# Start-up and one-hot plane schedule reworked: second table pack split on the tensor engine, planes moved between Vector and Scalar

A Trainium2 kernel in raw Bass, reviewed for correctness before it was run.

## The reference

~~~python
import numpy as np
import jax
import jax.numpy as jnp
def _softmax(x, axis=-1):
    return jax.nn.softmax(x, axis=axis)
def _gelu(x):
    return jax.nn.gelu(x, approximate=True)
def _silu(x):
    return jax.nn.silu(x)
def _sigmoid(x):
    return jax.nn.sigmoid(x)
def _layernorm(x, axis=-1, eps=1e-05):
    m = jnp.mean(x, axis=axis, keepdims=True)
    v = jnp.var(x, axis=axis, keepdims=True)
    return (x - m) / jnp.sqrt(v + eps)
def _scatter_add(tgt, idx, src, axis=0):
    return tgt.at[idx].add(src)
def _segment_sum(src, seg, n):
    return jax.ops.segment_sum(src, seg, n)
kernel_name = 'mk_dlrm_tower_d1_rec_r8_2d8ee4'
def setup_inputs(seed: int=0):
    np.random.seed(seed)
    _w = jnp.asarray
    def _rec_inputs():
        import jax
        import jax.numpy as jnp
        _tk = jax.random.key(seed)
        dense_ctx = jax.random.normal(jax.random.fold_in(_tk, 190), (2048, 16), jnp.float32)
        ids = jnp.stack([jax.random.randint(jax.random.fold_in(_tk, 200 + f), (2048,), 0, v, jnp.int32) for f, v in enumerate([12500, 1250, 1250, 125000, 1000, 1250, 12500, 1000, 12500, 125000, 1000, 12500, 1250, 1000, 125000, 1000])], axis=1)
        tbl_0 = 0.05 * jax.random.normal(jax.random.fold_in(_tk, 500 + 0), (12500, 16), jnp.float32)
        tbl_1 = 0.05 * jax.random.normal(jax.random.fold_in(_tk, 500 + 1), (1250, 16), jnp.float32)
        tbl_2 = 0.05 * jax.random.normal(jax.random.fold_in(_tk, 500 + 2), (1250, 16), jnp.float32)
        tbl_3 = 0.05 * jax.random.normal(jax.random.fold_in(_tk, 500 + 3), (125000, 16), jnp.float32)
        tbl_4 = 0.05 * jax.random.normal(jax.random.fold_in(_tk, 500 + 4), (1000, 16), jnp.float32)
        tbl_5 = 0.05 * jax.random.normal(jax.random.fold_in(_tk, 500 + 5), (1250, 16), jnp.float32)
        tbl_6 = 0.05 * jax.random.normal(jax.random.fold_in(_tk, 500 + 6), (12500, 16), jnp.float32)
        tbl_7 = 0.05 * jax.random.normal(jax.random.fold_in(_tk, 500 + 7), (1000, 16), jnp.float32)
        tbl_8 = 0.05 * jax.random.normal(jax.random.fold_in(_tk, 500 + 8), (12500, 16), jnp.float32)
        tbl_9 = 0.05 * jax.random.normal(jax.random.fold_in(_tk, 500 + 9), (125000, 16), jnp.float32)
        tbl_10 = 0.05 * jax.random.normal(jax.random.fold_in(_tk, 500 + 10), (1000, 16), jnp.float32)
        tbl_11 = 0.05 * jax.random.normal(jax.random.fold_in(_tk, 500 + 11), (12500, 16), jnp.float32)
        tbl_12 = 0.05 * jax.random.normal(jax.random.fold_in(_tk, 500 + 12), (1250, 16), jnp.float32)
        tbl_13 = 0.05 * jax.random.normal(jax.random.fold_in(_tk, 500 + 13), (1000, 16), jnp.float32)
        tbl_14 = 0.05 * jax.random.normal(jax.random.fold_in(_tk, 500 + 14), (125000, 16), jnp.float32)
        tbl_15 = 0.05 * jax.random.normal(jax.random.fold_in(_tk, 500 + 15), (1000, 16), jnp.float32)
        _rk = jax.random.fold_in(_tk, 7)
        r_x0 = -0.000233584 + 0.999828 * jax.random.normal(jax.random.fold_in(_rk, 101), (2048, 39, 16), jnp.float32)
        W_top1 = 0.0606339 * jax.random.normal(jax.random.fold_in(_tk, 801), (272, 512), jnp.float32)
        W_top2 = 0.0441942 * jax.random.normal(jax.random.fold_in(_tk, 802), (512, 256), jnp.float32)
        W_top3 = 0.0625 * jax.random.normal(jax.random.fold_in(_tk, 803), (256, 1), jnp.float32)
        b_top1 = jnp.zeros((512,), jnp.float32)
        b_top2 = jnp.zeros((256,), jnp.float32)
        return (dense_ctx, ids, tbl_0, tbl_1, tbl_2, tbl_3, tbl_4, tbl_5, tbl_6, tbl_7, tbl_8, tbl_9, tbl_10, tbl_11, tbl_12, tbl_13, tbl_14, tbl_15, r_x0, W_top1, b_top1, W_top2, b_top2, W_top3)
    dense_ctx, ids, tbl_0, tbl_1, tbl_2, tbl_3, tbl_4, tbl_5, tbl_6, tbl_7, tbl_8, tbl_9, tbl_10, tbl_11, tbl_12, tbl_13, tbl_14, tbl_15, r_x0, W_top1, b_top1, W_top2, b_top2, W_top3 = _rec_inputs()
    def _L0_rec_setup():
        import jax, jax.numpy as jnp
        import numpy as np
        B, S, F, D, K = (1024, 16, 39, 16, 16)
        key = jax.random.key(seed)
        k1, k2, k3, k4, k5 = jax.random.split(key, 5)
        xl = jax.random.normal(k1, (B, S, D), dtype=jnp.float32)
        x0 = jax.random.normal(k2, (B, F, D), dtype=jnp.float32)
        w = jnp.broadcast_to(jnp.eye(D, dtype=jnp.float32), (K, D, D)) + 0.02 * jax.random.normal(k3, (K, D, D), dtype=jnp.float32)
        alpha = jnp.ones((S * F, K), dtype=jnp.float32) + 0.02 * jax.random.normal(k4, (S * F, K), dtype=jnp.float32)
        hv = jnp.ones((K, D, 1), dtype=jnp.float32) + 0.02 * jax.random.normal(k5, (K, D, 1), dtype=jnp.float32)
        return {'xl': xl, 'x0': x0, 'w': w, 'alpha': alpha, 'hv': hv}
    _L0_rec_all = _L0_rec_setup()
    _L0_rec_in = {k: v for k, v in _L0_rec_all.items() if k in ('w', 'alpha', 'hv')}
    del _L0_rec_all
    return {'dense_ctx': dense_ctx, 'ids': ids, 'tbl_0': tbl_0, 'tbl_1': tbl_1, 'tbl_2': tbl_2, 'tbl_3': tbl_3, 'tbl_4': tbl_4, 'tbl_5': tbl_5, 'tbl_6': tbl_6, 'tbl_7': tbl_7, 'tbl_8': tbl_8, 'tbl_9': tbl_9, 'tbl_10': tbl_10, 'tbl_11': tbl_11, 'tbl_12': tbl_12, 'tbl_13': tbl_13, 'tbl_14': tbl_14, 'tbl_15': tbl_15, 'r_x0': r_x0, 'W_top1': W_top1, 'b_top1': b_top1, 'W_top2': W_top2, 'b_top2': b_top2, 'W_top3': W_top3, 'L0_rec_w': _L0_rec_in['w'], 'L0_rec_alpha': _L0_rec_in['alpha'], 'L0_rec_hv': _L0_rec_in['hv']}
def reference(dense_ctx, ids, tbl_0, tbl_1, tbl_2, tbl_3, tbl_4, tbl_5, tbl_6, tbl_7, tbl_8, tbl_9, tbl_10, tbl_11, tbl_12, tbl_13, tbl_14, tbl_15, r_x0, W_top1, b_top1, W_top2, b_top2, W_top3, L0_rec_w, L0_rec_alpha, L0_rec_hv):
    import jax
    import jax.numpy as jnp
    def _L0_rec_ref(xl, x0, w, alpha, hv):
        import jax, jax.numpy as jnp
        import numpy as np
        B, S, F, D, K = (1024, 16, 39, 16, 16)
        b, s, d = xl.shape
        f = x0.shape[1]
        A = jnp.repeat(x0, s, axis=1)
        Bm = jnp.repeat(xl, f, axis=2).reshape(b, s * f, d)
        out = jnp.einsum('bnh,bnd,nk,khd,kd->bkh', A, Bm, alpha, w, hv[..., 0])
        return out
    e = jnp.stack([tbl_0[ids[:, 0]], tbl_1[ids[:, 1]], tbl_2[ids[:, 2]], tbl_3[ids[:, 3]], tbl_4[ids[:, 4]], tbl_5[ids[:, 5]], tbl_6[ids[:, 6]], tbl_7[ids[:, 7]], tbl_8[ids[:, 8]], tbl_9[ids[:, 9]], tbl_10[ids[:, 10]], tbl_11[ids[:, 11]], tbl_12[ids[:, 12]], tbl_13[ids[:, 13]], tbl_14[ids[:, 14]], tbl_15[ids[:, 15]]], axis=1)
    z = _L0_rec_ref(e, r_x0, L0_rec_w, L0_rec_alpha, L0_rec_hv)
    z = z.reshape(z.shape[0], -1)
    h = jnp.concatenate([z, dense_ctx], axis=1)
    h = jnp.maximum(h @ W_top1 + b_top1, 0.0)
    h = jnp.maximum(h @ W_top2 + b_top2, 0.0)
    y = h @ W_top3
    return y
_drawn_inputs = setup_inputs
def setup_inputs(seed=0):
    import zlib
    import numpy as np
    out = dict(_drawn_inputs(seed))
    spreads = {'b_top1': (0.0, 0.1), 'b_top2': (0.0, 0.1)}
    factors = {}
    for name, (base, spread) in spreads.items():
        noise = np.random.default_rng([zlib.crc32(name.encode()), seed]).standard_normal(out[name].shape)
        drawn = base * np.exp(spread * noise) if base else spread * noise
        out[name] = jnp.asarray(drawn.astype(out[name].dtype))
    for name, factor in factors.items():
        out[name] = (out[name] * factor).astype(out[name].dtype)
    return out
~~~

## The kernel before

This version passed the check below.

Parts that the change does not touch are left out, as marked.

~~~python
from contextlib import ExitStack
import concourse.bass as bass
from concourse import mybir
B, F, S, D, K = 2048, 39, 16, 16, 16
P = 128
HB = 256
NH = B // HB
CH = 2 * HB
NCH = B // CH
UNITS = 2 * ((F + 7) // 8)
BT = CH // P
NT = B // P
FT = (F + 7) // 8
HP = D // 2
QH = HP // 2
CW = 8
ZW = 2 * K
H1, H2 = 512, 256
VOCAB = [12500, 1250, 1250, 125000, 1000, 1250, 12500, 1000, 12500, 125000, 1000, 12500, 1250, 1000, 125000, 1000]
TP = 125
HOT = [4, 1, 2, 5, 12, 7, 10, 13, 15]
N_FIRST = 4
KT = {f: VOCAB[f] // TP for f in HOT}
KT_AT = {f: sum(KT[g] for g in HOT[:n]) for n, f in enumerate(HOT)}
KT_ALL = sum(KT.values())
PACKS = [HOT[:N_FIRST], HOT[N_FIRST:]]
TABLE_LOADS = [[(0, 112), (112, TP)], [(0, TP)]]
PACK_K = [sum(KT[f] for f in pack) for pack in PACKS]
G = 2
GROUP = {f: KT[f] // G for f in HOT}
KINDS = [[4, 7, 10, 13, 15], [1, 2, 5, 12]]
PLACES = [GROUP[fs[0]] for fs in KINDS]
OF_KIND = slice(HOT.index(KINDS[1][0]), HOT.index(KINDS[1][-1]) + 1)
assert HOT[OF_KIND] == KINDS[1] and all(GROUP[f] == PLACES[kind] for kind in range(2) for f in KINDS[kind])
MASK_ORDER = KINDS[0] + KINDS[1]
MASK_AT = {f: sum(GROUP[g] for g in MASK_ORDER[:n]) for n, f in enumerate(MASK_ORDER)}
N_MASK = sum(GROUP.values())
N_PLACES = max(PLACES)
SIZES = [(0, len(HOT), -G), (0, len(HOT), -1)]
ROUND = float(3 << 22)
# ... lines 41 to 49 left out
FRONT_FILLS = [[[1, 2], [4]], [[5]], [[7, 10, 13]], [[12], [15]]]
HALF_FILLS = [[[4, 7, 10, 13]], [[15], [1, 2]], [[5, 12]]]
FILLS = [(_n, _runs) for _n in range(8) for _runs in (FRONT_FILLS if _n == 0 else HALF_FILLS)]
FIRST_FILLS = {_n: 0 if _n == 0 else len(FRONT_FILLS) + (_n - 1) * len(HALF_FILLS) for _n in range(9)}
# ... lines 54 to 64 left out
UH = FT
UNIT_OF = [0, 1, 4, 2, 3]
FILL_OF = [0, 0, 1, 2, 2]
FILL_STEPS = [[0, 1], [2], [3, 4]]
FILL_BLOCKS = [[0, 1], [4], [2, 3]]
X_TILES = 3
STEP_TILE = [0, 0, 1, 2, 2]
LAST_STEP = [1, 2, 4]
TILE_LOADS = [1, 2, 1]
TILE_ROWS = [32, 16, 32]
TILE_AT = [0, 64, 32]
X_ROWS = sum(TILE_ROWS)
NX = 5
NPROD = 4
Y_TILES, QT = 4, 32
GATHERED = [[[f for f in fs if f not in HOT] for fs in ([0, 1, 2, 3, 4, 5, 6], [13, 14, 15], [7, 8, 9, 10, 11, 12])] for n in range(NH)]
FILL_PACK = [max([p for p, pack in enumerate(PACKS[:2]) for f in pack if f < top]) for top in (7, 16, 16)]
# ... lines 82 to 90 left out
WINDOWS = _windows()
def window_start(f):
    base, inner = WINDOWS[f // 8]
    return base + 13 * (f % 8 // 2) + inner * (f % 2)
EC = max(window_start(f) for f in range(8 * FT)) + CW
assert max(window_start(f) for f in range(16)) + CW <= 7 * D and min(window_start(f) for f in range(32, F)) >= 13 * D
AT_IDENT, AT_H_MASK, AT_K_MASK, AT_ROW = 0, P, 3 * P, 3 * P + K
N_ROW = len(SIZES)
N_CONSTS = AT_ROW + N_ROW
IDS = NH * len(HOT)
STEPS = UH * NH
BEFORE = -1
PLANE_STEPS = {1: [BEFORE, BEFORE], 2: [4, 4], 3: [7, 8], **{n: [UH * (n - 1) - 4, UH * (n - 1) - 3] for n in range(4, NH)}}
PICK_STEPS = {1: [BEFORE, 2, 3], 2: [5, 5, 6], 3: [9, 10, 11], **{n: [UH * (n - 1) - 2, UH * (n - 1) - 1, UH * (n - 1)] for n in range(4, NH)}}
KEEP_STEPS = {1: [1, 2, 3], 2: [5, 6, 7], 3: [9, 10, 11], **{n: [UH * (n - 1) - 1, UH * (n - 1), UH * (n - 1) + 1] for n in range(4, NH)}}
PLANES, PICKS, KEEPS = {}, {}, {}
for _n in range(1, NH):
    for _g in range(G):
        PLANES.setdefault(PLANE_STEPS[_n][_g], []).append((_n, _g))
    for _i in range(3):
        PICKS.setdefault(PICK_STEPS[_n][_i], []).append(FIRST_FILLS[_n] + _i)
        KEEPS.setdefault(KEEP_STEPS[_n][_i], []).append(FIRST_FILLS[_n] + _i)
ACT_PLANES = 1
def planes_by(n):
    return G * (min(n, ACT_PLANES - 1) + 2) + max(n - ACT_PLANES + 1, 0)
def act_planes_by(n):
    return max(n - ACT_PLANES + 1, 0)
def kept_at(n, p):
    return 2 * p + 2 if n == 0 else FIRST_FILLS[n + 1]
PE_IDS = 1
JOBS = {BEFORE: [("ids", 0, j) for j in range(0, len(HOT), 2)]}
FIRST_JOBS = N_FIRST // 2
for _n in range(NH):
    for _t, _job in [(0, ("l1", _n, 0)), (1, ("l1", _n, 1)), (2, ("l2", _n, 0)), (4, ("l2", _n, 1)), (5, ("l3", _n, 0))][:4 + _n % 2]:
        JOBS.setdefault(min(UH * (_n + 1) + _t, STEPS), []).append(_job)
for _s in range(UH, STEPS + 1):
    JOBS.get(_s, []).sort(key=lambda job: job[1])
ALL_JOBS = [job for s in sorted(JOBS) for job in JOBS[s]]
JOB_AT = {job: n for n, job in enumerate(ALL_JOBS)}
def last_ids(n):
    return max(JOB_AT[job] for job in JOB_AT if job[:2] == ("ids", n))
CONTRACTS = {2: [0, 1], 3: [2], 4: [3], 5: [4]}
# ... lines 133 to 135 left out
GATHERS_AFTER = [-1, 1, 2]
def x0_loads(tile):
    return sum(TILE_LOADS[was % X_TILES] for was in range(tile % NX, tile + 1, NX))
CB = 8
CW1, CX = H1 // CB, B // CB
def program(nc, t):
    fp32, bf16, fp16, i32 = mybir.dt.float32, mybir.dt.bfloat16, mybir.dt.float16, mybir.dt.int32
    ALU, ACT = mybir.AluOpType, mybir.ActivationFunctionType
    AX = mybir.AxisListType
    ctx = ExitStack()
    with ctx:
        def sb(name, shape, dt):
            return ctx.enter_context(nc.sbuf_tensor(name, shape, dt))
        def sem(name):
            return ctx.enter_context(nc.semaphore(name))
        banks = [ctx.enter_context(nc.psum_tensor(f"bank{n}", [P, 512], fp32)) for n in range(8)]
# ... lines 152 to 190 left out
        spare = prod[:].rearrange("p a c -> p (a c)")
        n_win = FT * D // 2 * P // 2
        at_win = 2 * HP * HB
        windows_c = spare[:, at_win:at_win + n_win].bitcast(bf16).rearrange("p (g d c) -> p g d c", g=FT, d=D // 2)
        assert at_win + n_win <= NPROD * HP * HB
        def upper(of):
            return of[:].rearrange("p k d -> p (k d)").bitcast(bf16).rearrange("p (k d h) -> p k d h", d=D, h=2)[:, :, :, 1]
        parts = [upper(table), upper(rest), low[:]]
        zeros = sb("zeros", [P, 512], bf16)
        tower = sb("tower", [P, 12 * HB], fp32)
        h1 = tower[:, 0:4 * HB].rearrange("p (a c) -> p a c", a=H1 // P)
        h2 = tower[:, 4 * HB:8 * HB].rearrange("p (a c) -> p a c", a=H2 // P)
        z_t = tower[:, 8 * HB:12 * HB].rearrange("p (n a c) -> p n a c", n=2, a=2)
        ab_t = tower[:, 0:2 * FT * P].rearrange("p (s m) -> p s m", s=2)
        ctx_x = sb("ctx_x", [32 + D, B], fp32)
        ctx_w = sb("ctx_w", [32 + D, H1], fp32)
# ... lines 207 to 238 left out
        in_x0 = [sem(f"in_x0_{slot}") for slot in range(NX)]
        gathered = [[sem(f"gathered_{n}_{j}") for j in range(3)] for n in range(NH)]
        y_stored = [sem(f"y_stored_{n}") for n in range(2)]
        warm_set = sem("warm_set")
        ids_cast = sem("ids_cast")
        padded = sem("padded")
        v_made = sem("v_made")
        v_spread = sem("v_spread")
        alpha_split = sem("alpha_split")
        alpha_rest = sem("alpha_rest")
        rest_made = [sem(f"rest_made_{p}") for p in range(2)]
        low_made = [sem(f"low_made_{p}") for p in range(2)]
        zeros_set = sem("zeros_set")
        ab_summed = sem("ab_summed")
        alpha_cleared = sem("alpha_cleared")
        ab_t_kept = sem("ab_t_kept")
        m_summed = sem("m_summed")
        m_kept = sem("m_kept")
        hot_made = sem("hot_made")
# ... lines 258 to 268 left out
        t_filled = sem("t_filled")
        t_emptied = sem("t_emptied")
        N_CTX_LOADS = 4
        block = ctx.enter_context(nc.Block())
        ab_bank = [win_bank[1], win_bank[1], win_bank[2], win_bank[2], win_bank[2]]
        M_SUMS = [([0, 1], z_bank), ([4], win_bank[1]), ([2, 3], win_bank[2])]
        ab_at, in_bank = [0, P, 0, P, 2 * P], [2, 2, 5, 5, 5]
        def fill_at(n, j):
            return 3 * n + j
        def pack_slice(p):
            return slice(KT_AT[PACKS[p][0]], KT_AT[PACKS[p][0]] + PACK_K[p])
        ids_rows = t["ids_half"].rearrange("f (n b) -> (f n) b", n=NH)[0:IDS, :].rearrange("(n f) b -> n f b", n=NH)
        @block.sync
        def _(sp):
            def load_x0(tile):
                n, j = divmod(tile, X_TILES)
                row = n * X_ROWS + TILE_AT[j]
                if tile >= NX:
                    was_n, was_j = divmod(tile - NX, X_TILES)
                    sp.wait_ge(prod_made, was_n * UH + LAST_STEP[was_j] + 1)
                loads = TILE_LOADS[j]
                for i in range(loads):
                    sp.dma_start(x0[i:P:loads, tile % NX, :], t["x0"][row:row + TILE_ROWS[j], :].unsqueeze(1).to_broadcast(
                        [TILE_ROWS[j], P // (TILE_ROWS[j] * loads), HP * HB])).then_inc(in_x0[tile % NX], 16)
            def load_table(p):
                for f in PACKS[p]:
                    rows = t[f"tbl_{f}"].rearrange("(r k) d -> r (k d)", r=TP)
                    for lo, hi in TABLE_LOADS[p]:
                        sp.dma_start(table[lo:hi, KT_AT[f]:KT_AT[f] + KT[f], :].rearrange("r k d -> r (k d)"), rows[lo:hi, :]
                                     ).then_inc(in_table[p], 16)
            def load_ids(n):
                if n >= 2:
                    sp.wait_ge(hot_made, planes_by(n - 2))
                    if n - 2 >= ACT_PLANES:
                        sp.wait_ge(apart_made, act_planes_by(n - 2))
                sp.dma_start(ids_b[:, n % 2, :, :].rearrange("p f b -> p (f b)"), ids_rows[n].rearrange("f b -> (f b)").unsqueeze(0)
                             .to_broadcast([P, len(HOT) * HB])).then_inc(in_ids_b[n], 16)
            def load_ctx():
                rows = t["w1_ctx"].rearrange("(r a) c -> r a c", a=CB)
                for at in (0, 32):
                    sp.dma_start(ctx_x[at:at + D, :].rearrange("r (a c) -> r a c", a=CB), rows[:, :, CW1:]).then_inc(in_ctx, 16)
                    sp.dma_start(ctx_w[at:at + D, :].rearrange("r (a c) -> r a c", a=CB), rows[:, :, 0:CW1]).then_inc(in_ctx, 16)
            def store_y(pair):
                sp.wait_ge(t_emptied, JOB_AT["l3", 2 * pair + 1, 0] + 1)
                sp.dma_start(t["out"][2 * pair:2 * pair + 2].rearrange("h (q b) -> (h q) b", q=Y_TILES // 2), y_rows[0:P:QT, pair % 2, :]
                             ).then_inc(y_stored[pair % 2], 16)
            ids = t["ids"].rearrange("(t p) f -> p t f", p=P)
            sp.dma_start(ids_all[:, 0:2, :], ids[:, 0:2, :]).then_inc(in_ids_0, 16)
            load_table(0)
            sp.dma_start(h8_mask[:], t["consts"][:, AT_H_MASK:AT_H_MASK + 2]).then_inc(in_h8, 16)
            sp.dma_start(w_hv[:], t["w_hv"].rearrange("(a p) h -> p a h", p=P)).then_inc(in_w_hv, 16)
            sp.wait_ge(ids_cast, 1)
            sp.dma_start(ids_rows[1], ids_half[1:IDS:NH, :]).then_inc(ids_stored[0], 16)
            load_table(1)
            sp.dma_start(ids_all[:, 2:, :], ids[:, 2:, :]).then_inc(in_ids, 16)
            sp.wait_ge(ids_stored[0], 16)
            load_ids(1)
            load_x0(0)
            sp.dma_start(h4_mask[:], t["consts"][0:P:2, AT_H_MASK:AT_H_MASK + 2].unsqueeze(0).to_broadcast([2, P // 2, 2])).then_inc(in_h4, 16)
            for n in range(2, NH):
                sp.dma_start(ids_rows[n], ids_half[n:IDS:NH, :]).then_inc(ids_stored[1], 16)
            sp.wait_ge(gathered[0][0], 16 * 2 * len(GATHERED[0][0]))
            load_x0(1)
            sp.wait_ge(gathered[0][1], 16 * 2 * len(GATHERED[0][1]))
            load_x0(2)
            sp.wait_ge(gathered[0][2], 16 * 2 * len(GATHERED[0][2]))
            sp.dma_start(b_w3[:], t["b_w3"]).then_inc(in_b_w3, 16)
            sp.wait_ge(ids_stored[1], 16 * (NH - 2))
            load_ids(2)
            load_x0(3)
            sp.wait_ge(prod_made, 2)
            load_ctx()
            sp.dma_start(w1_z[:], t["w1_z"].rearrange("(a p) n -> p a n", p=P)).then_inc(in_w1, 16)
            sp.wait_ge(prod_made, 4)
            load_x0(4)
            sp.dma_start(w2[:], t["w2"].rearrange("(a p) n -> p a n", p=P)).then_inc(in_w2, 16)
            load_ids(3)
            for tile in range(NX, X_TILES * NH):
# ... lines 347 to 353 left out
            for n in range(2):
                sp.wait_ge(y_stored[n], 16 * NH // 4)
        @block.gpsimd
        def _(pool):
            pool.wait_ge(in_ids_0, 16)
            for n in range(NH):
                if n == 1:
                    pool.wait_ge(in_ids, 16)
                for j in range(3):
                    if UH * (n - 1) + GATHERS_AFTER[j] > 0:
                        pool.wait_ge(prod_made, UH * (n - 1) + GATHERS_AFTER[j])
                    for f in GATHERED[n][j]:
                        for tile in range(2 * n, 2 * n + 2):
                            nc.gpsimd.indirect_dma_start(
                                out=e[:, tile, f * D:(f + 1) * D], out_offset=None, in_=t[f"tbl_{f}"][:, :],
                                in_offset=bass.IndirectOffsetOnAxis(ap=ids_all[:, tile, f:f + 1], axis=0)
                            ).then_inc(gathered[n][j], 16)
        @block.vector
        def _(dve):
            def make_plane(n, g, pack=None):
                lo, hi = (0, len(HOT)) if pack is None else (N_FIRST * pack, N_FIRST if pack == 0 else len(HOT))
                if g == 0 and n >= PE_IDS:
                    dve.wait_ge(in_ids_b[n], 16)
                elif g == 0:
                    dve.wait_ge(t_emptied, FIRST_JOBS if pack == 0 else last_ids(n) + 1)
                if g == 1 and n >= ACT_PLANES:
                    return
                if g == 0 and n >= 2:
                    dve.wait_ge(rows_picked, FIRST_FILLS[n - 1])
                nc.vector.tensor_scalar(onehot[:, n % 2, g, lo:hi, :], ids_b[0:TP, n % 2, lo:hi, :],
                                        row_of[0:TP, 0:1], float(g), ALU.subtract, ALU.is_equal).then_inc(hot_made, 1)
            def mask_rows(i):
                n, fill = FILLS[i]
                dve.wait_ge(rows_picked, i + 1)
                if i in FIRST_FILLS.values() and n <= 2:
                    dve.wait_ge(mask_made, n + 1)
                if i >= 2:
                    dve.wait_ge(rows_kept, i - 1)
                at = 0
                for fs in spans(fill):
                    cols, places_in = slice(at, at + 2 * width(fs)), width(fs) // D
                    on = bass.AP(mask, 2 * n * N_MASK + MASK_AT[fs[0]], [[NT * N_MASK, P], [N_MASK, 2], [1, places_in], [0, D]])
                    made = nc.vector.tensor_tensor(masked[:, i % 2, cols].rearrange("p (t m d) -> p t m d", t=2, d=D),
                                                   o_bank[i % 2][:, cols].rearrange("p (t m d) -> p t m d", t=2, d=D), on, ALU.mult)
                    at += 2 * width(fs)
                made.then_inc(rows_masked, 1)
            def sum_rows(i):
                n, fill = FILLS[i]
                dve.wait_ge(rows_masked, i + 1)
# ... lines 403 to 414 left out
                made.then_inc(rows_kept, 1)
            def split_table(p):
                ks = pack_slice(p)
                dve.wait_ge(in_table[p], 16 * len(TABLE_LOADS[p]) * len(PACKS[p]))
                nc.vector.tensor_tensor(rest[:, ks, :], table[:, ks, :], parts[0][:, ks, :], ALU.subtract).then_inc(rest_made[p], 1)
                dve.wait_ge(rest_made[p], 1)
                nc.vector.tensor_tensor(low[:, ks, :], rest[:, ks, :], parts[1][:, ks, :], ALU.subtract).then_inc(low_made[p], 1)
            def make_inverse():
                wide_from, wide_to = OF_KIND.start * NH, OF_KIND.stop * NH
# ... lines 424 to 429 left out
            def group_ids():
# ... lines 431 to 434 left out
                nc.vector.tensor_scalar(ids_half[:], ids_q[:], ROUND, -ROUND, ALU.add, ALU.add).then_inc(ids_cast, 1)
            def make_mask(at, lo, hi):
                every = [(m, KINDS[kind], first, number, apart, sum(map(len, KINDS[:kind]))) for kind, m in enumerate(PLACES)
                         for first, number, apart in runs(KINDS[kind])]
# ... lines 439 to 442 left out
                dve.wait_ge(place_made, 3 * at + 1)
                nc.vector.tensor_scalar(id_r[:, lo:hi, :], id_q[:, lo:hi, :], ROUND, -ROUND, ALU.add, ALU.add).then_inc(place_made, 1)
                dve.wait_ge(place_made, 3 * at + 2)
                for m, fs, first, number, apart, col in every:
# ... lines 447 to 451 left out
                for kind, m in enumerate(PLACES):
                    nf = len(KINDS[kind])
                    col = kind * len(KINDS[0])
                    made = nc.vector.tensor_tensor(
                        mask[:, lo:hi, MASK_AT[KINDS[kind][0]]:MASK_AT[KINDS[kind][0]] + nf * m].rearrange("p t (f m) -> p t f m", m=m),
                        id_q[:, lo:hi, col:col + nf].unsqueeze(3).to_broadcast([P, hi - lo, nf, m]),
                        places[:, 0:m].unsqueeze(1).unsqueeze(1).to_broadcast([P, hi - lo, nf, m]), ALU.is_equal)
                made.then_inc(mask_made, 1)
            nc.vector.memset(zeros[:], 0.0).then_inc(zeros_set, 1)
            nc.vector.memset(warm[:], 0.0).then_inc(warm_set, 1)
            nc.vector.memset(e[:, :, S * D:], 0.0).then_inc(padded, 1)
            nc.vector.memset(w3_col[:], 0.0).then_inc(w3_cleared, 1)
            nc.vector.memset(alpha_p[:], 0.0).then_inc(alpha_cleared, 1)
            dve.wait_ge(in_ident, 16)
            nc.vector.tensor_copy(pick[:], ident[0:IDS, 0:IDS]).then_inc(pick_made, 1)
            for place in range(N_PLACES):
                made = nc.vector.memset(places[:, place:place + 1], float(place))
# ... lines 469 to 487 left out
            for g in range(G):
                make_plane(0, g, 0)
            for g in range(G):
                make_plane(0, g, 1)
            split_table(0)
            dve.wait_ge(v_made, 1)
            for a in range(2):
                made = nc.vector.tensor_tensor(
                    v_diag[:, a, :].rearrange("p (g k h) -> p g k h", g=HP, k=K),
                    v_dk[:, a, :].rearrange("p (g h) -> p g h", g=HP).unsqueeze(2).to_broadcast([P, HP, K, 2]),
                    k_mask.unsqueeze(1).unsqueeze(3).to_broadcast([P, HP, K, 2]), ALU.mult)
            made.then_inc(v_spread, 1)
            split_table(1)
            mask_rows(0)
            mask_rows(1)
            sum_rows(0)
            sum_rows(1)
            dve.wait_ge(in_ids, 16)
            make_mask(1, 2, 4)
            mask_rows(2)
            mask_rows(3)
            sum_rows(2)
            sum_rows(3)
            for plane in PLANES[BEFORE]:
                make_plane(*plane)
            def multiply(s):
                n, g = divmod(s, UH)
                tile = n * X_TILES + STEP_TILE[g]
                j = FILL_OF[g]
                dve.wait_ge(in_x0[tile % NX], 16 * x0_loads(tile))
                dve.wait_ge(win_turned, fill_at(n, j) + 1)
                if s >= NPROD:
                    dve.wait_ge(z_summed, s - NPROD + 1)
                elif s > 1:
                    dve.wait_ge(ab_summed, FT)
                at = FILL_STEPS[j].index(g) * HB
                nc.vector.tensor_tensor(
                    prod[:, s % NPROD, :].rearrange("p (q b) -> p q b", q=HP), x0[:, tile % NX, :].rearrange("p (q b) -> p q b", q=HP),
                    win_bank[j][:, at:at + HB].unsqueeze(1).to_broadcast([P, HP, HB]), ALU.mult).then_inc(prod_made, 1)
            for s in range(STEPS):
                multiply(s)
                if s == 5:
                    make_mask(2, 4, NT)
                for i in KEEPS.get(s, []):
                    mask_rows(i)
                for plane in PLANES.get(s, []):
                    make_plane(*plane)
                for i in KEEPS.get(s, []):
                    sum_rows(i)
                if s == 4:
                    dve.wait_ge(in_b_w3, 16)
# ... lines 539 to 541 left out
        def _(act):
            def empty(job):
                kind, n, m = job
                src = t_bank[JOB_AT[job] % 2]
                act.wait_ge(t_filled, JOB_AT[job] + 1)
                if kind == "ids":
                    if n >= 2 and m == 0:
                        act.wait_ge(hot_made, planes_by(n - 2))
                    hi = min(m + 2, len(HOT))
                    made = nc.scalar.copy(ids_b[0:TP, n % 2, m:hi, :].rearrange("p f b -> p (f b)"), src[0:TP, 0:(hi - m) * HB])
# ... lines 552 to 557 left out
                else:
                    pair = n // 2
                    if pair >= 2:
                        act.wait_ge(y_stored[pair % 2], 16 * (pair // 2))
                    made = nc.scalar.copy(y_rows[:, pair % 2, :], src[:, 0:2 * HB // Y_TILES])
                made.then_inc(t_emptied, 1)
            def spread_e(n, j):
                act.wait_ge(rows_kept, kept_at(n, FILL_PACK[j]))
                for i in range(j + 1):
                    act.wait_ge(gathered[n][i], 16 * 2 * len(GATHERED[n][i]))
                if n >= 2:
                    act.wait_ge(win_turned, fill_at(n - 2, j) + 1)
                if n == 0 and j == 1:
                    act.wait_ge(padded, 1)
                for ft in FILL_BLOCKS[j]:
                    base, inner = WINDOWS[ft]
                    for lo in range(2):
                        src = bass.AP(e, 2 * n * EC + base + inner * lo, [[NT * EC, P], [EC, 2], [13, 4], [0, 2], [1, CW]])
                        dst = bass.AP(e_cols, n % 2 * 2 * UH * P + ft * P + 2 * CW * lo,
                                      [[4 * UH * P, P], [UH * P, 2], [4 * CW, 4], [CW, 2], [1, CW]])
                        made = nc.scalar.copy(dst, src)
                made.then_inc(e_spread, 1)
            def find_apart(n):
                act.wait_ge(in_ids_b[n], 16)
                if n == ACT_PLANES:
                    act.wait_ge(row_set, 1)
                nc.scalar.activation(apart[:], ids_b[0:TP, n % 2, :, :], ACT.Abs, bias=next_row[0:TP, :], scale=-1.0).then_inc(apart_made, 1)
            def make_plane(n):
                act.wait_ge(apart_made, act_planes_by(n))
                if n >= 2:
                    act.wait_ge(rows_picked, FIRST_FILLS[n - 1])
                nc.scalar.activation(onehot[:, n % 2, 1, :, :], apart[:], ACT.Relu, bias=one[0:TP, :], scale=-1.0).then_inc(hot_made_act, 1)
            def keep_ab(ft):
                act.wait_ge(ab_summed, in_bank[ft])
                src = ab_bank[ft][:, ab_at[ft]:ab_at[ft] + P].rearrange("p (s m c) -> p s m c", s=2, c=CW)
                for a in range(2):
                    made = nc.scalar.copy(ab_t[:, :, ft * P:(ft + 1) * P].rearrange("p s (m h c) -> p s m h c", h=2, c=CW)[:, a],
                                          src[:, a].unsqueeze(2).to_broadcast([P, 8, 2, CW]))
                made.then_inc(ab_t_kept, 1)
            def keep_z(n):
                act.wait_ge(z_summed, UH * (n + 1))
                nc.scalar.copy(z_t[:, n % 2, :, :].rearrange("p a c -> p (a c)"), z_bank[:]).then_inc(z_kept, 1)
            def cut_m(n, mask):
                units, bank = M_SUMS[n]
                act.wait_ge(m_summed, n + 1)
                for h in range(2):
                    made = nc.scalar.activation(
                        m_w[:, units[0]:units[-1] + 1, :].rearrange("p u (a h) -> p (u a) h", h=2)[:, :, h],
                        bank[:, 0:len(units) * 2 * P].rearrange("p (a h) -> p a h", h=2)[:, :, h], ACT.Copy, scale=mask[:, h:h + 1])
                made.then_inc(m_kept, 1)
            act.dma_start(ids_hot[:], t["ids_t"][0:len(HOT), :].rearrange("f (n b) -> (f n) b", n=NH)).then_inc(in_ids_hot, 16)
            act.dma_start(ident, t["consts"][:, AT_IDENT:AT_IDENT + P]).then_inc(in_ident, 16)
            act.dma_start(small[:], t["consts"][:, AT_K_MASK:N_CONSTS]).then_inc(in_small, 16)
            act.dma_start(alpha[:], t["alpha"].rearrange("(g p) k -> p g k", p=P)).then_inc(in_alpha, 16)
            act.wait_ge(warm_set, 1)
            nc.scalar.activation(warm[:, 1:2], warm[:, 0:1], ACT.Identity)
            act.dma_start(windows_c[:, 0:2], t["windows_c"][:, 0:2].bitcast(bf16)).then_inc(in_win[0], 16)
            act.dma_start(windows_c[:, 2:], t["windows_c"][:, 2:].bitcast(bf16)).then_inc(in_win[1], 16)
            for job in JOBS[BEFORE]:
                empty(job)
            for ft in range(2):
                keep_ab(ft)
            act.wait_ge(in_w_hv, 16)
            for a in range(2):
                made = nc.scalar.activation(v_dk[:, a, :], w_hv[:, a, 0:D], ACT.Copy, scale=w_hv[:, a, D:D + 1])
            made.then_inc(v_made, 1)
            for ft in range(2, FT):
                keep_ab(ft)
            act.wait_ge(in_h8, 16)
            act.wait_ge(in_h4, 16)
            spread_e(0, 0)
            find_apart(1)
            cut_m(0, h4_mask[:])
            make_plane(1)
            cut_m(1, h8_mask[:])
            spread_e(0, 1)
            cut_m(2, h4_mask[:])
            for s in range(STEPS):
                n, g = divmod(s, UH)
                jobs = JOBS.get(s, [])
                if g == 0 and n > 1 and n % 2 == 1:
                    empty(jobs[0])
                    jobs = jobs[1:]
                if g == 0 and n > 0:
                    keep_z(n - 1)
                if g in (0, 1) and s > 0:
                    spread_e(n, g + 1)
                elif g == 3 and n + 1 < NH:
                    spread_e(n + 1, 0)
                for plane_n, plane_g in PLANES.get(s, []):
                    if plane_g == 0:
                        find_apart(plane_n)
                    else:
                        make_plane(plane_n)
                if s == UH:
                    act.wait_ge(in_b_w3, 16)
                for job in jobs:
                    empty(job)
            keep_z(NH - 1)
            for job in JOBS[STEPS]:
                empty(job)
        @block.tensor
        def _(pe):
            def fill_t(job):
# ... lines 662 to 664 left out
                if at >= 2:
                    pe.wait_ge(t_emptied, at if kind == "l1" and m == 0 else at - 1)
                if kind == "ids":
                    pe.wait_ge(ids_cast, 1)
                    for f in range(m, min(m + 2, len(HOT))):
                        row = f * NH + n
                        made = nc.tensor.matmul(out[0:TP, (f - m) * HB:(f - m + 1) * HB], pick[:, row:row + 1].to_broadcast([IDS, TP]),
                                                ids_half[:], start=True, stop=True)
                elif kind == "l1":
                    if m == 0:
                        for block in range(H1 // P):
                            rows = slice(32 * (block % 2), 32 * (block % 2) + D)
                            nc.tensor.matmul(t_bank[(at + block) % 2][:, block // 2 * HB:(block // 2 + 1) * HB],
                                             ctx_w[rows, block * P:(block + 1) * P], ctx_x[rows, n * HB:(n + 1) * HB],
                                             start=block < 2, stop=False, skip_group_check=True)
                        pe.wait_ge(z_kept, n + 1)
                    for i in range(2):
                        w = slice((m + 2 * i) * P, (m + 2 * i + 1) * P)
# ... lines 683 to 685 left out
                elif kind == "l2":
                    for k in (0, 2, 1, 3):
                        if m == 0:
                            pe.wait_ge(t_emptied, JOB_AT["l1", n, k % 2] + 1)
                        made = nc.tensor.matmul(out[:, 0:HB], w2[:, k, m * P:(m + 1) * P], h1[:, k, :], start=k == 0, stop=k == 3)
                else:
                    yw = 2 * HB // Y_TILES
                    if n == 1:
                        pe.wait_ge(w3_set, 1)
                    for k in range(H2 // P):
                        pe.wait_ge(t_emptied, JOB_AT["l2", n, k] + 1)
                        for q in range(Y_TILES):
                            made = nc.tensor.matmul(out[q * QT:(q + 1) * QT, 0:yw], w3_col[:, k, :], h2[:, k, q * yw:(q + 1) * yw],
                                                    start=k == 0, stop=k == H2 // P - 1)
                made.then_inc(t_filled, 1)
            def pick_rows(i):
                n, fill = FILLS[i]
                if n == 0:
                    pe.wait_ge(hot_made, G if i < 2 else 2 * G)
                else:
                    pe.wait_ge(hot_made, planes_by(n))
                    if n >= ACT_PLANES:
                        pe.wait_ge(hot_made_act, act_planes_by(n))
                if i >= 2:
                    pe.wait_ge(rows_masked, i - 1)
                at, first = 0, True
                for fs in spans(fill):
                    for tile in range(2):
                        for f in fs:
                            m = GROUP[f]
                            for g in range(G):
                                for part in range(3):
                                    made = nc.tensor.matmul(o_bank[i % 2][:, at:at + m * D], onehot[:, n % 2, g, HOT.index(f), tile * P:(tile + 1) * P],
                                                            parts[part][:, KT_AT[f] + g * m:KT_AT[f] + (g + 1) * m, :], start=first,
                                                            stop=g == G - 1 and part == 2, skip_group_check=True)
                                    first = False
                            at += m * D
                made.then_inc(rows_picked, 1)
            def turn_windows(n, j):
                if n == 0 and j > 0:
                    pe.wait_ge(m_kept, 2 if j == 1 else 3)
                if n > 0:
                    pe.wait_ge(prod_made, UH * (n - 1) + FILL_STEPS[j][-1] + 1)
                pe.wait_ge(e_spread, fill_at(n, j) + 1)
                at = FILL_BLOCKS[j][0] * P
                for i in range(len(FILL_STEPS[j])):
# ... lines 732 to 738 left out
            def contract(s):
                n, g = divmod(s, UH)
                if g == 0 and n > 0:
                    pe.wait_ge(z_kept, n)
                if n == 0 and g in (0, 2, 3):
                    pe.wait_ge(m_kept, 1 if g == 0 else 2 if g == 2 else 3)
                pe.wait_ge(prod_made, s + 1)
                for hp in range(HP):
                    a, q = divmod(hp, QH)
# ... lines 748 to 751 left out
            def sum_ab(ft):
# ... lines 753 to 759 left out
                made.then_inc(ab_summed, 1)
            def sum_m(n):
                units, bank = M_SUMS[n]
                for i, g in enumerate(units):
# ... lines 764 to 769 left out
                made.then_inc(m_summed, 1)
            pe.wait_ge(zeros_set, 1)
            for _ in range(6):
                nc.tensor.matmul(win_bank[0][:], zeros[:, 0:P], zeros[:], start=True, stop=True)
            pe.wait_ge(pick_made, 1)
            for job in JOBS[BEFORE]:
                fill_t(job)
            pe.wait_ge(alpha_split, 3)
            pe.wait_ge(in_win[0], 16)
            sum_ab(0)
            sum_ab(1)
            pe.wait_ge(low_made[0], 1)
            pick_rows(0)
            pick_rows(1)
            pe.wait_ge(in_win[1], 16)
            for ft in range(2, FT):
                sum_ab(ft)
            pe.wait_ge(low_made[1], 1)
            pick_rows(2)
            pick_rows(3)
            pe.wait_ge(in_ident, 16)
            turn_windows(0, 0)
            pe.wait_ge(v_spread, 1)
            pe.wait_ge(ab_t_kept, FT)
            sum_m(0)
            for i in PICKS[BEFORE]:
                pick_rows(i)
            sum_m(1)
            sum_m(2)
            for s in range(STEPS):
                n, g = divmod(s, UH)
                if s == 2:
                    for unit in CONTRACTS[2]:
                        contract(unit)
                    for i in PICKS[2]:
# ... lines 805 to 825 left out
                if s == UH:
                    for i in fills:
                        pick_rows(i)
                    turn_windows(n, 1)
                    pe.wait_ge(in_ctx, 16 * N_CTX_LOADS)
                    pe.wait_ge(in_w1, 16)
                if s == UH + 2:
                    pe.wait_ge(in_w2, 16)
                for job in JOBS.get(s, []):
                    if job[0] != "l3":
# ... lines 836 to 858 left out
def kernel(**inputs):
# ... lines 860 to 881 left out
    t = {name.removesuffix("_dram"): nc.dram_tensor(name, value.shape, mybir.dt.from_np(value.dtype), kind="ExternalInput").ap()
         for name, value in arrays.items()}
    t["ids_half"] = nc.dram_tensor("ids_half_dram", (S, B), mybir.dt.float16).ap()
    t["w1_ctx_parts"] = nc.dram_tensor("w1_ctx_parts_dram", (3, D, CB, CW1 + CX), mybir.dt.bfloat16).ap()
    out = nc.dram_tensor("out_dram", (B, 1), mybir.dt.float32, kind="ExternalOutput").ap()
# ... lines 887 to 890 left out
~~~

## The change

The change shortens the Vector engine's work before the first multiply. The residues of the second table pack are now formed on the tensor engine, by adding the table through the identity and subtracting its bf16 parts through a negated identity, and Scalar copies them out. The Scalar engine makes the second one-hot plane only for halves 1 and 2, and Vector makes it for the rest. Masks, plane steps, loads and the PE prologue are reordered so that the first products start earlier.

~~~diff
--- before.py
+++ after.py
@@ -99,9 +99,9 @@
 N_CONSTS = AT_ROW + N_ROW
 IDS = NH * len(HOT)
 STEPS = UH * NH
 BEFORE = -1
-PLANE_STEPS = {1: [BEFORE, BEFORE], 2: [4, 4], 3: [7, 8], **{n: [UH * (n - 1) - 4, UH * (n - 1) - 3] for n in range(4, NH)}}
+PLANE_STEPS = {1: [0, 0], 2: [4, 4], 3: [7, 8], **{n: [UH * (n - 1) - 4, UH * (n - 1) - 3] for n in range(4, NH)}}
 PICK_STEPS = {1: [BEFORE, 2, 3], 2: [5, 5, 6], 3: [9, 10, 11], **{n: [UH * (n - 1) - 2, UH * (n - 1) - 1, UH * (n - 1)] for n in range(4, NH)}}
 KEEP_STEPS = {1: [1, 2, 3], 2: [5, 6, 7], 3: [9, 10, 11], **{n: [UH * (n - 1) - 1, UH * (n - 1), UH * (n - 1) + 1] for n in range(4, NH)}}
 PLANES, PICKS, KEEPS = {}, {}, {}
 for _n in range(1, NH):
@@ -109,13 +109,13 @@
         PLANES.setdefault(PLANE_STEPS[_n][_g], []).append((_n, _g))
     for _i in range(3):
         PICKS.setdefault(PICK_STEPS[_n][_i], []).append(FIRST_FILLS[_n] + _i)
         KEEPS.setdefault(KEEP_STEPS[_n][_i], []).append(FIRST_FILLS[_n] + _i)
-ACT_PLANES = 1
+ACT_HALVES = (1, 2)
 def planes_by(n):
-    return G * (min(n, ACT_PLANES - 1) + 2) + max(n - ACT_PLANES + 1, 0)
+    return G * (n + 2) - act_planes_by(n)
 def act_planes_by(n):
-    return max(n - ACT_PLANES + 1, 0)
+    return sum(of <= n for of in ACT_HALVES)
 def kept_at(n, p):
     return 2 * p + 2 if n == 0 else FIRST_FILLS[n + 1]
 PE_IDS = 1
 JOBS = {BEFORE: [("ids", 0, j) for j in range(0, len(HOT), 2)]}
@@ -195,8 +195,9 @@
         assert at_win + n_win <= NPROD * HP * HB
         def upper(of):
             return of[:].rearrange("p k d -> p (k d)").bitcast(bf16).rearrange("p (k d h) -> p k d h", d=D, h=2)[:, :, :, 1]
         parts = [upper(table), upper(rest), low[:]]
+        minus = sb("minus", [P, P], bf16)
         zeros = sb("zeros", [P, 512], bf16)
         tower = sb("tower", [P, 12 * HB], fp32)
         h1 = tower[:, 0:4 * HB].rearrange("p (a c) -> p a c", a=H1 // P)
         h2 = tower[:, 4 * HB:8 * HB].rearrange("p (a c) -> p a c", a=H2 // P)
@@ -247,8 +248,10 @@
         alpha_split = sem("alpha_split")
         alpha_rest = sem("alpha_rest")
         rest_made = [sem(f"rest_made_{p}") for p in range(2)]
         low_made = [sem(f"low_made_{p}") for p in range(2)]
+        rest_summed = sem("rest_summed")
+        minus_made = sem("minus_made")
         zeros_set = sem("zeros_set")
         ab_summed = sem("ab_summed")
         alpha_cleared = sem("alpha_cleared")
         ab_t_kept = sem("ab_t_kept")
@@ -274,8 +277,10 @@
         M_SUMS = [([0, 1], z_bank), ([4], win_bank[1]), ([2, 3], win_bank[2])]
         ab_at, in_bank = [0, P, 0, P, 2 * P], [2, 2, 5, 5, 5]
         def fill_at(n, j):
             return 3 * n + j
+        REST_PIECES = [(0, 512, t_bank[0]), (512, PACK_K[1] * D, t_bank[1])]
+        REST_AT = KT_AT[PACKS[1][0]] * D
         def pack_slice(p):
             return slice(KT_AT[PACKS[p][0]], KT_AT[PACKS[p][0]] + PACK_K[p])
         ids_rows = t["ids_half"].rearrange("f (n b) -> (f n) b", n=NH)[0:IDS, :].rearrange("(n f) b -> n f b", n=NH)
         @block.sync
@@ -298,9 +303,9 @@
                                      ).then_inc(in_table[p], 16)
             def load_ids(n):
                 if n >= 2:
                     sp.wait_ge(hot_made, planes_by(n - 2))
-                    if n - 2 >= ACT_PLANES:
+                    if n - 2 in ACT_HALVES:
                         sp.wait_ge(apart_made, act_planes_by(n - 2))
                 sp.dma_start(ids_b[:, n % 2, :, :].rearrange("p f b -> p (f b)"), ids_rows[n].rearrange("f b -> (f b)").unsqueeze(0)
                              .to_broadcast([P, len(HOT) * HB])).then_inc(in_ids_b[n], 16)
             def load_ctx():
@@ -318,18 +323,18 @@
             sp.dma_start(h8_mask[:], t["consts"][:, AT_H_MASK:AT_H_MASK + 2]).then_inc(in_h8, 16)
             sp.dma_start(w_hv[:], t["w_hv"].rearrange("(a p) h -> p a h", p=P)).then_inc(in_w_hv, 16)
             sp.wait_ge(ids_cast, 1)
             sp.dma_start(ids_rows[1], ids_half[1:IDS:NH, :]).then_inc(ids_stored[0], 16)
+            sp.dma_start(ids_all[:, 2:, :], ids[:, 2:, :]).then_inc(in_ids, 16)
             load_table(1)
-            sp.dma_start(ids_all[:, 2:, :], ids[:, 2:, :]).then_inc(in_ids, 16)
+            load_x0(0)
             sp.wait_ge(ids_stored[0], 16)
             load_ids(1)
-            load_x0(0)
             sp.dma_start(h4_mask[:], t["consts"][0:P:2, AT_H_MASK:AT_H_MASK + 2].unsqueeze(0).to_broadcast([2, P // 2, 2])).then_inc(in_h4, 16)
+            sp.wait_ge(gathered[0][0], 16 * 2 * len(GATHERED[0][0]))
+            load_x0(1)
             for n in range(2, NH):
                 sp.dma_start(ids_rows[n], ids_half[n:IDS:NH, :]).then_inc(ids_stored[1], 16)
-            sp.wait_ge(gathered[0][0], 16 * 2 * len(GATHERED[0][0]))
-            load_x0(1)
             sp.wait_ge(gathered[0][1], 16 * 2 * len(GATHERED[0][1]))
             load_x0(2)
             sp.wait_ge(gathered[0][2], 16 * 2 * len(GATHERED[0][2]))
             sp.dma_start(b_w3[:], t["b_w3"]).then_inc(in_b_w3, 16)
@@ -375,19 +380,19 @@
                 if g == 0 and n >= PE_IDS:
                     dve.wait_ge(in_ids_b[n], 16)
                 elif g == 0:
                     dve.wait_ge(t_emptied, FIRST_JOBS if pack == 0 else last_ids(n) + 1)
-                if g == 1 and n >= ACT_PLANES:
+                if g == 1 and n in ACT_HALVES:
                     return
                 if g == 0 and n >= 2:
                     dve.wait_ge(rows_picked, FIRST_FILLS[n - 1])
                 nc.vector.tensor_scalar(onehot[:, n % 2, g, lo:hi, :], ids_b[0:TP, n % 2, lo:hi, :],
                                         row_of[0:TP, 0:1], float(g), ALU.subtract, ALU.is_equal).then_inc(hot_made, 1)
             def mask_rows(i):
                 n, fill = FILLS[i]
                 dve.wait_ge(rows_picked, i + 1)
-                if i in FIRST_FILLS.values() and n <= 2:
-                    dve.wait_ge(mask_made, n + 1)
+                if i in (0, FIRST_FILLS[1], FIRST_FILLS[4]):
+                    dve.wait_ge(mask_made, 1 if i == 0 else 2 if n == 1 else 3)
                 if i >= 2:
                     dve.wait_ge(rows_kept, i - 1)
                 at = 0
                 for fs in spans(fill):
@@ -496,21 +501,14 @@
                     v_diag[:, a, :].rearrange("p (g k h) -> p g k h", g=HP, k=K),
                     v_dk[:, a, :].rearrange("p (g h) -> p g h", g=HP).unsqueeze(2).to_broadcast([P, HP, K, 2]),
                     k_mask.unsqueeze(1).unsqueeze(3).to_broadcast([P, HP, K, 2]), ALU.mult)
             made.then_inc(v_spread, 1)
-            split_table(1)
+            dve.wait_ge(in_ids, 16)
+            make_mask(1, 2, 8)
             mask_rows(0)
             mask_rows(1)
             sum_rows(0)
             sum_rows(1)
-            dve.wait_ge(in_ids, 16)
-            make_mask(1, 2, 4)
-            mask_rows(2)
-            mask_rows(3)
-            sum_rows(2)
-            sum_rows(3)
-            for plane in PLANES[BEFORE]:
-                make_plane(*plane)
             def multiply(s):
                 n, g = divmod(s, UH)
                 tile = n * X_TILES + STEP_TILE[g]
                 j = FILL_OF[g]
@@ -525,10 +523,15 @@
                     prod[:, s % NPROD, :].rearrange("p (q b) -> p q b", q=HP), x0[:, tile % NX, :].rearrange("p (q b) -> p q b", q=HP),
                     win_bank[j][:, at:at + HB].unsqueeze(1).to_broadcast([P, HP, HB]), ALU.mult).then_inc(prod_made, 1)
             for s in range(STEPS):
                 multiply(s)
-                if s == 5:
-                    make_mask(2, 4, NT)
+                if s == 1:
+                    mask_rows(2)
+                    mask_rows(3)
+                    sum_rows(2)
+                    sum_rows(3)
+                if s == 10:
+                    make_mask(2, 8, NT)
                 for i in KEEPS.get(s, []):
                     mask_rows(i)
                 for plane in PLANES.get(s, []):
                     make_plane(*plane)
@@ -576,11 +579,17 @@
                         dst = bass.AP(e_cols, n % 2 * 2 * UH * P + ft * P + 2 * CW * lo,
                                       [[4 * UH * P, P], [UH * P, 2], [4 * CW, 4], [CW, 2], [1, CW]])
                         made = nc.scalar.copy(dst, src)
                 made.then_inc(e_spread, 1)
+            def keep_rest(n):
+                act.wait_ge(rest_summed, n + 1)
+                out = rest if n == 0 else low
+                for lo, hi, bank in REST_PIECES:
+                    made = nc.scalar.copy(out[:].rearrange("p k d -> p (k d)")[:, REST_AT + lo:REST_AT + hi], bank[0:TP, 0:hi - lo])
+                made.then_inc(rest_made[1] if n == 0 else low_made[1], 1)
             def find_apart(n):
                 act.wait_ge(in_ids_b[n], 16)
-                if n == ACT_PLANES:
+                if n == ACT_HALVES[0]:
                     act.wait_ge(row_set, 1)
                 nc.scalar.activation(apart[:], ids_b[0:TP, n % 2, :, :], ACT.Abs, bias=next_row[0:TP, :], scale=-1.0).then_inc(apart_made, 1)
             def make_plane(n):
                 act.wait_ge(apart_made, act_planes_by(n))
@@ -612,44 +621,47 @@
             act.wait_ge(warm_set, 1)
             nc.scalar.activation(warm[:, 1:2], warm[:, 0:1], ACT.Identity)
             act.dma_start(windows_c[:, 0:2], t["windows_c"][:, 0:2].bitcast(bf16)).then_inc(in_win[0], 16)
             act.dma_start(windows_c[:, 2:], t["windows_c"][:, 2:].bitcast(bf16)).then_inc(in_win[1], 16)
+            act.wait_ge(in_ident, 16)
+            nc.scalar.mul(minus[:], ident, -1.0).then_inc(minus_made, 1)
             for job in JOBS[BEFORE]:
                 empty(job)
             for ft in range(2):
                 keep_ab(ft)
             act.wait_ge(in_w_hv, 16)
             for a in range(2):
                 made = nc.scalar.activation(v_dk[:, a, :], w_hv[:, a, 0:D], ACT.Copy, scale=w_hv[:, a, D:D + 1])
             made.then_inc(v_made, 1)
+            keep_rest(0)
             for ft in range(2, FT):
                 keep_ab(ft)
+            keep_rest(1)
             act.wait_ge(in_h8, 16)
             act.wait_ge(in_h4, 16)
             spread_e(0, 0)
+            cut_m(0, h4_mask[:])
             find_apart(1)
-            cut_m(0, h4_mask[:])
             make_plane(1)
             cut_m(1, h8_mask[:])
+            cut_m(2, h4_mask[:])
             spread_e(0, 1)
-            cut_m(2, h4_mask[:])
             for s in range(STEPS):
                 n, g = divmod(s, UH)
                 jobs = JOBS.get(s, [])
                 if g == 0 and n > 1 and n % 2 == 1:
                     empty(jobs[0])
                     jobs = jobs[1:]
                 if g == 0 and n > 0:
                     keep_z(n - 1)
+                if s == 2:
+                    find_apart(2)
+                if s == 3:
+                    make_plane(2)
                 if g in (0, 1) and s > 0:
                     spread_e(n, g + 1)
                 elif g == 3 and n + 1 < NH:
                     spread_e(n + 1, 0)
-                for plane_n, plane_g in PLANES.get(s, []):
-                    if plane_g == 0:
-                        find_apart(plane_n)
-                    else:
-                        make_plane(plane_n)
                 if s == UH:
                     act.wait_ge(in_b_w3, 16)
                 for job in jobs:
                     empty(job)
@@ -697,15 +709,31 @@
                         for q in range(Y_TILES):
                             made = nc.tensor.matmul(out[q * QT:(q + 1) * QT, 0:yw], w3_col[:, k, :], h2[:, k, q * yw:(q + 1) * yw],
                                                     start=k == 0, stop=k == H2 // P - 1)
                 made.then_inc(t_filled, 1)
+            def sum_rest(n):
+                if n == 0:
+                    pe.wait_ge(in_table[1], 16 * len(TABLE_LOADS[1]) * len(PACKS[1]))
+                    pe.wait_ge(t_emptied, len(JOBS[BEFORE]))
+                    pe.wait_ge(minus_made, 1)
+                    rows = table[:].rearrange("p k d -> p (k d)")
+                    for lo, hi, bank in REST_PIECES:
+                        nc.tensor.matmul(bank[0:TP, 0:hi - lo], ident[0:TP, 0:TP], rows[:, REST_AT + lo:REST_AT + hi], start=True, stop=False,
+                                         skip_group_check=True)
+                else:
+                    pe.wait_ge(rest_made[1], 1)
+                for lo, hi, bank in REST_PIECES:
+                    ks = slice((REST_AT + lo) // D, (REST_AT + hi) // D)
+                    made = nc.tensor.matmul(bank[0:TP, 0:hi - lo], minus[0:TP, 0:TP], parts[n][:, ks, :], start=False, stop=n == 1,
+                                            skip_group_check=True)
+                made.then_inc(rest_summed, 1)
             def pick_rows(i):
                 n, fill = FILLS[i]
                 if n == 0:
                     pe.wait_ge(hot_made, G if i < 2 else 2 * G)
                 else:
                     pe.wait_ge(hot_made, planes_by(n))
-                    if n >= ACT_PLANES:
+                    if n in ACT_HALVES:
                         pe.wait_ge(hot_made_act, act_planes_by(n))
                 if i >= 2:
                     pe.wait_ge(rows_masked, i - 1)
                 at, first = 0, True
@@ -780,23 +808,25 @@
             sum_ab(1)
             pe.wait_ge(low_made[0], 1)
             pick_rows(0)
             pick_rows(1)
+            pe.wait_ge(in_ident, 16)
+            sum_rest(0)
             pe.wait_ge(in_win[1], 16)
             for ft in range(2, FT):
                 sum_ab(ft)
+            sum_rest(1)
+            pe.wait_ge(v_spread, 1)
+            pe.wait_ge(ab_t_kept, FT)
+            sum_m(0)
+            turn_windows(0, 0)
             pe.wait_ge(low_made[1], 1)
             pick_rows(2)
             pick_rows(3)
-            pe.wait_ge(in_ident, 16)
-            turn_windows(0, 0)
-            pe.wait_ge(v_spread, 1)
-            pe.wait_ge(ab_t_kept, FT)
-            sum_m(0)
+            sum_m(1)
+            sum_m(2)
             for i in PICKS[BEFORE]:
                 pick_rows(i)
-            sum_m(1)
-            sum_m(2)
             for s in range(STEPS):
                 n, g = divmod(s, UH)
                 if s == 2:
                     for unit in CONTRACTS[2]:
~~~

## The check

The check is the build for the chip, then a run in the instruction-level simulator with its race detector on. The run must end, and the outputs must be finite and agree with the reference within bounds. The ways it can end:

A. it passes
B. a data race: two accesses to the same memory (SBUF, PSUM or DRAM) that nothing orders, a PSUM bank conflict among them
C. a semaphore race: a wait that different increments can meet, or an increment or clear that is not ordered with a wait and can change what the wait sees
D. deadlock or hang: instructions wait on each other for ever, whether the build finds the cycle, the simulator stops, or the run times out
E. NaN or inf turns up in an output or on the way
F. wrong values: finite, but they differ from the reference by more than the check allows
G. a read of memory that was never written or still holds another tile's data, or an access out of bounds
H. the build refuses the kernel: no space, an operand or instruction that the hardware rules do not allow, or a check of the builder such as low-precision accumulation
I. the chip stops the program with an error

## The review, before the run

**Split of pack 1.** `REST_AT` is 38·16 = 608 and `PACK_K[1]*D` is 672. The pieces are therefore 512 columns in `t_bank[0]` and 160 in `t_bank[1]`, and `ks` is 38..70 and 70..80. All divide evenly and each fits one bank.
- PE waits for `in_table[1]` (five loads, 80), `t_emptied` 5 and `minus_made`. `in_ident` is waited just before.
- The banks are free because all five ids jobs have been emptied.
- Scalar reads after `rest_summed`. PE adds again only after `rest_made[1]`, so no access to either bank overlaps.
- The next user of `t_bank` is the l1 job at step 5. Its `t_emptied` count does not cover `keep_rest(1)`, but PE has already waited `low_made[1]` before `pick_rows(2)`.
- Only the first matmul per bank has `start=True`, and no other write falls between the two rounds. The second round therefore adds. Scalar reads a partial sum before `stop`, which the Trainium skill's PSUM page allows when synchronised. Every column read has been written.
- Arithmetic: table − upper(table), then − upper(rest), as before. Off-diagonal zeros meet finite data only. Rows are 0..124 throughout.
- Writes to `rest` and `low` start at column 608, apart from pack 0.

**Plane counts.** `planes_by` gives 4, 5, 6, 8, 10, 12 for n = 0..5. Vector increments `hot_made` four times for n=0, once each for n=1 and n=2, then twice per half, which matches. `hot_made_act` reaches 1 and 2, and PE waits for it only at those halves.

`ids_b` reuse:
- `load_ids(3)` waits 5 and apart 1.
- `load_ids(4)` waits 6 and apart 2.
- `load_ids(5)` waits 8, which covers both Vector planes of half 3.

`onehot` reuse is held by `rows_picked >= FIRST_FILLS[n-1]`. It stands in the g=0 call, which precedes g=1 on Vector. Scalar's own `make_plane(2)` waits for 4.

**Masks.** `make_mask(1, 2, 8)` covers halves 1 to 3. `make_mask(2, 8, NT)` runs at s=10, and fill 13, the first of half 4, is masked at s=14. Waits of 1, 2, 3 at fills 0, 4, 13 cover the rest in order.

**Deadlock in the prologue.**
- `spread_e(0,0)` needs `rows_kept` 2, which Vector reaches before `multiply(0)`.
- `turn_windows(0,0)` follows `sum_m(0)` and needs only that spread. It releases multiplies 0 and 1.
- `pick_rows(2)` and `(3)` need `rows_masked` 1 and 2, both earlier on Vector.
- `sum_m(1)` and `sum_m(2)` precede `pick_rows(4)`, so `cut_m(1)` and `cut_m(2)` cannot block on it.
- `pick_rows(4)` needs `hot_made` 5 (Vector s=0), `hot_made_act` 1 (Scalar, after `cut_m(0)`) and `rows_masked` 3 (Vector s=1).
- `spread_e(0,1)` needs `rows_kept` 4, also Vector s=1, which does not wait for it.
- `keep_rest(0)` stands before `keep_ab(2)`, and PE issues `sum_rest(0)` before those sums.

**Deadlock later.** `pick_rows(10)` at step 9 now needs the plane made after `multiply(8)`. That multiply needs window 6 and `z_summed` 5, due at earlier PE steps. `load_ids(5)`, `(6)` and `(7)` wait on multiplies 8, 12 and 17, which use x0 tiles 5, 7 and 10. SP should have issued those first, though its loop body is left out. `find_apart(2)` at s=2 needs `in_ids_b[2]`, which SP loads before any `prod_made` wait.

**Loads.** `load_x0(0)` writes a fresh slot. The moved stores still precede the `ids_stored[1]` wait of 96. `prod` slots 0 and 1 lie below `at_win`, so earlier multiplies do not touch `windows_c`.

**Build.** `minus` adds 256 bytes per partition, and two semaphores are new. All visible uses of `ACT_PLANES` and `PLANES[BEFORE]` are replaced.

Least trusted: the read of the `t_bank` partial sums between the two rounds of `sum_rest`, and the new Vector plane at s=8 against the PE order.

A 88%, B 3%, C 1%, D 3%, E 0.5%, F 1.5%, G 1%, H 1.5%, I 0.5%

Forecast: A

## The result

The version failed with a data race.

~~~text
RaceCondition: Single-core race (core 0)
WRITE(apart) without proper synchronization with prior op READ(apart) which is Activation instruction #37, but this WRITE is only synchronized with Activation instructions through #36.
Prior Instruction I-1007 : ACT Activation wait:S[apart_made]>=1 out=[dt.bfloat16@onehot_set+6912:[[9216, 125], [1, 2304]]] in=[dt.float16@apart_set:[[2304, 125], [1, 2304]], dt.float32@one_set:[[1, 125], [1, 1]], -1, 0] func=ActivationFunctionType.Relu  update:S[hot_made_act]++1
Current Instruction I-1029 : ACT Activation wait:S[in_ids_b_2]>=16 out=[dt.float16@apart_set:[[2304, 125], [1, 2304]]] in=[dt.float16@ids_b_set:[[4608, 125], [1, 2304]], dt.float32@next_row_set:[[1, 125], [1, 1]], -1, 0] func=ActivationFunctionType.Abs  update:S[apart_made]++1
~~~

## The repair

A later version passed the same check. Against the failing version:

~~~diff
--- before.py
+++ after.py
@@ -584,18 +584,20 @@
                 act.wait_ge(rest_summed, n + 1)
                 out = rest if n == 0 else low
                 for lo, hi, bank in REST_PIECES:
                     made = nc.scalar.copy(out[:].rearrange("p k d -> p (k d)")[:, REST_AT + lo:REST_AT + hi], bank[0:TP, 0:hi - lo])
                 made.then_inc(rest_made[1] if n == 0 else low_made[1], 1)
             def find_apart(n):
                 act.wait_ge(in_ids_b[n], 16)
                 if n == ACT_HALVES[0]:
                     act.wait_ge(row_set, 1)
+                if act_planes_by(n) > 1:
+                    act.wait_ge(hot_made_act, act_planes_by(n) - 1)
                 nc.scalar.activation(apart[:], ids_b[0:TP, n % 2, :, :], ACT.Abs, bias=next_row[0:TP, :], scale=-1.0).then_inc(apart_made, 1)
             def make_plane(n):
                 act.wait_ge(apart_made, act_planes_by(n))
                 if n >= 2:
                     act.wait_ge(rows_picked, FIRST_FILLS[n - 1])
                 nc.scalar.activation(onehot[:, n % 2, 1, :, :], apart[:], ACT.Relu, bias=one[0:TP, :], scale=-1.0).then_inc(hot_made_act, 1)
             def keep_ab(ft):
                 act.wait_ge(ab_summed, in_bank[ft])
                 src = ab_bank[ft][:, ab_at[ft]:ab_at[ft] + P].rearrange("p (s m c) -> p s m c", s=2, c=CW)
~~~

## Why

**The two instructions.** The prior instruction I-1007 waits `apart_made>=1`, has the function Relu and updates `hot_made_act`. That is the activation of Scalar's `make_plane(1)`. Its output offset 6912 is 3·2304, the second plane of odd slot 1.

The current instruction I-1029 waits `in_ids_b_2` and has the function Abs. That is `find_apart(2)`. Both name the whole of `apart`, 2304 elements on 125 partitions. `apart[:]` carries no half index, so there is one buffer, and each half in `ACT_HALVES` rewrites it.

**What each wait orders.** `make_plane(1)` waits for `apart_made`, so the read of half 1 follows its write. The next write, in `find_apart(2)`, has only `act.wait_ge(in_ids_b[n], 16)`; the `row_set` wait applies to half 1 alone. Nothing there says that the earlier read has finished.

Both instructions are on the Scalar engine, in program order, but the detector does not take that as order. It credits the write with Activation instructions "through #36". This fits `find_apart(1)`, which stands directly before `make_plane(1)` and which `apart_made` covers. The read is #37.

**Why the version before passed.** It had the same unguarded `find_apart`, but called it for half 2 at step 4. At step 3 Scalar had run `spread_e(1, 0)`, which waits `rows_kept` for `FIRST_FILLS[2]` = 7. Fills 4 to 6 belong to half 1.

PE's `pick_rows(4)` waits `hot_made_act` 1 before it raises `rows_picked` to 5. Vector's `mask_rows(4)` waits for that, and its sum raises `rows_kept`. So a chain ran from the end of `make_plane(1)` through PE and Vector back to Scalar, before the second write.

**What the change did.** It replaced the loop over `PLANES` with `if s == 2: find_apart(2)`, which stands before the `spread_e(1, 0)` of step 3. The waits that Scalar meets between the two accesses are these:
- `m_summed` 2 and 3, in `cut_m(1)` and `cut_m(2)`;
- `rows_kept` 4, `gathered` and `padded`, in `spread_e(0, 1)` and `spread_e(0, 2)`;
- `in_ids_b[2]`.

`rows_kept` 4 covers fills 0 to 3, all of half 0, which need no Scalar plane. SP's `load_ids(2)` waits `hot_made` 4, which Vector raises. The `m_summed` path reaches PE before `pick_rows(4)`. None of them carries `hot_made_act` 1.

**The repair.** `if act_planes_by(n) > 1:` with `act.wait_ge(hot_made_act, act_planes_by(n) - 1)` makes half 2 wait for `hot_made_act` 1. That increment is attached to the activation that reads `apart`, so the wait means that the read is complete. Half 1 has no earlier reader and does not wait. This cures the missing edge and does not merely quiet the detector. It adds no cycle, because `make_plane(1)` precedes it on the same engine.

The repair holds nothing else, and the repaired version passed. The rest of the change, with `sum_rest`, the plane counts, the masks and the loads, is therefore not the cause of any failure in this check.

A second remedy, calling `find_apart(2)` and then `make_plane(2)` after the `spread_e(1, 0)` of step 3, would restore the old chain by position alone (not run). Both calls would have to move, since `make_plane(2)` waits for the `apart_made` that `find_apart(2)` raises and now stands before that `spread_e(1, 0)`.

**Not settled.** The message names one race and shows no wrong value.

## On a chip

Harm on a chip looks unlikely, but no run shows it. The code puts ten other Scalar instructions between the read and the rewrite, and the Trainium skill's PSUM page states that ScalarE's queue is strict FIFO, while its "ScalarE: Activation LUTs" page gives about 93 ns of overlap between back-to-back activations. Those pages do not measure a write after a read on ScalarE, so this is an inference.

## The review in hindsight

The review missed the fault and gave B 3%. It lists `ids_b`, `onehot`, the masks, `rest`, `low` and the banks, but never `apart` as a buffer with a writer and a reader.

The step that came nearest is "`find_apart(2)` at s=2 needs `in_ids_b[2]`, which SP loads before any `prod_made` wait." That is right as far as it goes, but it asks only whether the wait can be met, not what the instruction overwrites. The line "`load_ids(3)` waits 5 and apart 1" uses `apart_made` only as a guard on `ids_b`. The review does not ask whether two activations on one engine order themselves.

The code showed the gap. `apart[:]` has no index by half, and `find_apart` waits for nothing that `make_plane` raises. The diff moves the second call from step 4 to step 2, ahead of `spread_e(1, 0)`. Asking which Scalar wait before step 2 implies `hot_made_act` 1 gives none, since `rows_kept` 4 covers only half 0.

The checks of the `t_bank` partial sums and of the plane order, which the review trusted least, stand: the repaired version leaves both as they were and passes.

## What to carry to other kernels

When a change moves an instruction earlier, list the waits that used to stand in front of it and ask which accesses they ordered by a chain through other engines. For this race detector, a single buffer written and read by compute instructions of one engine, as `apart` is by Scalar's activations, still needs, between the read and the next write, an explicit drain or a wait that implies, directly or by a chain, that the read has finished. Put that wait in the routine that rewrites the buffer, on a semaphore that the reading instruction raises, so that the order does not rest on a chain that a later move can break. Check also that the call still stands after that read, since a wait placed ahead of it on the same engine would hang.
